# A change to a kernel

A Trainium2 kernel in raw Bass. Each change is traced through the code before it is run; then its result is given, and at the end why.

## The inputs

From the reference program:

~~~python
kernel_name = 'mk_sandwich_d1_jaxref_r8_e0248d'
_drawn_inputs = setup_inputs
def setup_inputs(seed: int=0):
    np.random.seed(seed)
    _w = jnp.asarray
    def _L0_attn_setup():
        import jax, jax.numpy as jnp
        import numpy as np
        B, T, C = (4, 512, 128)
        key = jax.random.key(seed)
        ks = jax.random.split(key, 6)
        s = 1.0 / np.sqrt(C)
        x = jax.random.normal(ks[0], (B, T, C), dtype=jnp.float32)
        Wi = jax.random.uniform(ks[1], (C, C), jnp.float32, -s, s)
        bi = jax.random.uniform(ks[2], (C,), jnp.float32, -s, s)
        Wr = jax.random.uniform(ks[3], (C, C), jnp.float32, -s, s)
        br = jax.random.uniform(ks[4], (C,), jnp.float32, -s, s)
        cap_lambda = jax.random.uniform(ks[5], (1,), jnp.float32, 0.9, 0.999)
        return {'x': x, 'Wi': Wi, 'bi': bi, 'Wr': Wr, 'br': br, 'cap_lambda': cap_lambda}
    _L0_attn_in = _L0_attn_setup()
    def _L0_ffn_setup():
        import jax, jax.numpy as jnp
        import numpy as np
        E = 32
        K = 4
        H = 128
        I = 96
        ROUTED_SCALING_FACTOR = 1.0
        key = jax.random.key(seed)
        k0, k1, k2, k3, k4, k5 = jax.random.split(key, 6)
        return {'hidden_states': jax.random.normal(k0, (1, 256, H), jnp.float32), 'gate_w': jax.random.normal(k1, (E, H), jnp.float32) * 0.02, 'w1': jax.random.normal(k2, (E, H, I), jnp.float32) * 0.02, 'w3': jax.random.normal(k3, (E, H, I), jnp.float32) * 0.02, 'w2': jax.random.normal(k4, (E, I, H), jnp.float32) * 0.02, 'e_bias': jax.random.normal(k5, (E,), jnp.float32) * 0.02}
    _L0_ffn_in = _L0_ffn_setup()
    _d = {'L0_attn_x': _L0_attn_in['x'], 'L0_attn_Wi': _L0_attn_in['Wi'], 'L0_attn_bi': _L0_attn_in['bi'], 'L0_attn_Wr': _L0_attn_in['Wr'], 'L0_attn_br': _L0_attn_in['br'], 'L0_attn_cap_lambda': _L0_attn_in['cap_lambda'], 'L0_ffn_gate_w': _L0_ffn_in['gate_w'], 'L0_ffn_w1': _L0_ffn_in['w1'], 'L0_ffn_w3': _L0_ffn_in['w3'], 'L0_ffn_w2': _L0_ffn_in['w2'], 'L0_ffn_e_bias': _L0_ffn_in['e_bias']}
    _x0 = _d['L0_attn_x']
    _d['L0_attn_x'] = jax.random.normal(jax.random.fold_in(jax.random.key(seed), 1), (16, 256, 128), dtype=_x0.dtype)
    del _x0
    return _d
def setup_inputs(seed=0):
    import zlib
    import numpy as np
    out = dict(_drawn_inputs(seed))
    spreads = {}
    factors = {'L0_attn_br': 4.451}
    for name, (base, spread) in spreads.items():
        noise = np.random.default_rng([zlib.crc32(name.encode()), seed]).standard_normal(out[name].shape)
        drawn = base * np.exp(spread * noise) if base else spread * noise
        out[name] = jnp.asarray(drawn.astype(out[name].dtype))
    for name, factor in factors.items():
        out[name] = (out[name] * factor).astype(out[name].dtype)
    return out
~~~

## The kernel

This version passes the check below. Parts that the changes do not touch are left out, as marked.

~~~python
from contextlib import ExitStack
import concourse.bass as bass
from concourse import mybir
ALU = mybir.AluOpType
ACT = mybir.ActivationFunctionType
AX_X = mybir.AxisListType.X
F32 = mybir.dt.float32
F16 = mybir.dt.float16
U32 = mybir.dt.uint32
I32 = mybir.dt.int32
P = 128
EPS = 1e-5
K = 4
GT = 4
HALVES = 2
SLOTS = 8
BODY = SLOTS // 2
ROUND = 2.0 ** 23
def sandwich_kernel(nc: bass.Bass, x, Wi, bi, Wr, br, cap, gate_w, w1, w3, w2, e_bias, out, xs, ys):
    B, T, C = x.shape
    E, _, I = w1.shape
    TILES = B * T // P
    G = TILES // GT
    GH = G // HALVES
    TH = TILES // HALVES
    GC = GT * P
    SEQ = T
    REGION = TH * P + P
    MAX_BLOCKS = ys[0].shape[0] // P
    FIXED = TH * K // 2 - BODY
    EX = E + 1
# ... lines 32 to 34 left out
    with ExitStack() as ctx:
        def sb(name, shape, dt=F32):
            return ctx.enter_context(nc.sbuf_tensor(name, shape, dt))
        def sem(name):
            return ctx.enter_context(nc.semaphore(name))
        bank = [ctx.enter_context(nc.psum_tensor(f"bank{i}", [P, 512], F32)) for i in range(8)]
        ps_xnT, ps_zi, ps_zr, ps_h, ps_x2T, ps_logit, ps_pos, ps_tab = bank
        ps_xbT, ps_gu, ps_aT, ps_y = (bank[2 * i:2 * i + 2] for i in range(4))
        wi_raw, wr_raw, gate_raw = sb("wi_raw", [P, C]), sb("wr_raw", [P, C]), sb("gate_raw", [E, C])
        wiT, wrT, gateT = sb("wiT", [C, P]), sb("wrT", [C, P]), sb("gateT", [C, E])
        w13, w2s = sb("w13", [C, E, 2, I]), sb("w2s", [I, E, C])
        bias_i, bias_r, decay = sb("bias_i", [P, 1]), sb("bias_r", [P, 1]), sb("decay", [P, 6])
        ebias, ebias_half = sb("ebias", [P, E]), sb("ebias_half", [P, E])
        ident, zeros, eps_c = sb("ident", [P, P]), sb("zeros", [P, P]), sb("eps_c", [P, 1])
        before, ones = sb("before", [P, P], F16), sb("ones", [P, P], F16)
        base_f, base = sb("base_f", [P, E]), sb("base", [P, E], F16)
        tri, in_total = sb("tri", [EX, EX], F16), sb("in_total", [EX, 1], F16)
        round_up, region_c, expert_c = sb("round_up", [EX, 1]), sb("region_c", [EX, 1]), sb("expert_c", [EX, 1])
        block_no, block_row, ones_ex = sb("block_no", [EX, P]), sb("block_row", [1, P]), sb("ones_ex", [EX, P])
        x_sb, xn2_all = sb("x_sb", [P, TILES, C]), sb("xn2_all", [P, TILES, C])
        row_xs, row_ys = sb("row_xs", [P, TILES, K], U32), sb("row_ys", [P, TILES, K], U32)
        val_all, top_rows = sb("val_all", [P, TILES, E]), sb("top_rows", [P, TILES, 8])
        th_all, wt_all = sb("th_all", [P, TILES, E]), sb("wt_all", [P, TILES, K])
# ... lines 58 to 66 left out
        PAD = 4
        biased, left = sb("biased", [P, GT, E + PAD]), sb("left", [P, GT, E + PAD])
        top = sb("top", [P, GT, 2, 8])
        mask = sb("mask", [P, GT, E], F16)
        seen = [sb(f"seen{h}", [P, EX], F16) for h in range(HALVES)]
        quot, nblk, upto = sb("quot", [EX, 1]), sb("nblk", [EX, 1], F16), sb("upto", [EX, 1])
        first, cnt_row, unpack = sb("first", [EX, 1]), sb("cnt_row", [EX, 1]), sb("unpack", [EX, 1])
        below, owner, spread = sb("below", [EX, P]), sb("owner", [EX, P]), sb("spread", [EX, EX])
        steps_f = sb("steps_f", [1, 1])
        unpack_all = [sb(f"unpack_all{h}", [P, E]) for h in range(HALVES)]
        expert_of = [sb(f"expert_of{h}", [1, P], I32) for h in range(HALVES)]
        row_of = [sb(f"row_of{h}", [1, P], I32) for h in range(HALVES)]
# ... lines 79 to 99 left out
        pe_zi, pe_zr, a_ti, a_tr, a_at, a_at2, a_bq, v_gated, v_gx, v_scan, pe_h = (sem(n) for n in (
            "pe_zi", "pe_zr", "a_ti", "a_tr", "a_at", "a_at2", "a_bq", "v_gated", "v_gx", "v_scan", "pe_h"))
        v_sth, v_varh, a_stdh, v_rstdh, v_shifth, a_hn, v_x1 = (sem(n) for n in (
            "v_sth", "v_varh", "a_stdh", "v_rstdh", "v_shifth", "a_hn", "v_x1"))
        v_st2, v_var2, a_std2, v_rstd2, v_xn2, pe_x2T, a_x2T, pe_logit, a_th = (sem(n) for n in (
            "v_st2", "v_var2", "a_std2", "v_rstd2", "v_xn2", "pe_x2T", "a_x2T", "pe_logit", "a_th"))
        v_biased, v_top, v_left, v_mask, pe_pos, v_val, v_seen, v_rowf, v_row = (sem(n) for n in (
            "v_biased", "v_top", "v_left", "v_mask", "pe_pos", "v_val", "v_seen", "v_rowf", "v_row"))
        pe_cnt, v_nblk, pe_cum, v_owner, pe_tab, v_tab = (sem(n) for n in (
            "pe_cnt", "v_nblk", "pe_cum", "v_owner", "pe_tab", "v_tab"))
        v_quot, v_upto = sem("v_quot"), sem("v_upto")
        v_ysm, v_ysv, v_yst, v_ysrow = sem("v_ysm"), sem("v_ysv"), sem("v_yst"), sem("v_ysrow")
        v_weigh, v_wt = sem("v_weigh"), sem("v_wt")
# ... lines 113 to 122 left out
        def ge(eng, s, n):
            if not isinstance(n, int) or n > 0:
                eng.wait_ge(s, n)
        def wait_apart(eng, s, n):
            if not isinstance(n, int):
                eng.to_reg(n)
            eng.wait_ge(s_const, 2)
            eng.wait_ge(s, n)
        def real(g):
            return 0 <= g < G
        def tile(t):
            return x_sb[:, t, :]
        def steps_value(eng, h):
            eng.wait_ge(v_tab, h + 1)
            return eng.value_load(steps_of[h][0:1, 0:1], min_val=TH * K // SLOTS - 3, max_val=MAX_BLOCKS // SLOTS - 3)
        def rows_loader(eng, name, n):
            regs = [eng.alloc_register(f"{name}{i}") for i in range(n)]
            def load(table, at, top):
                eng.load(regs, table[0:1, bass.ds(at, n)])
                return [eng.snap(r, min_val=0, max_val=top) for r in regs]
            return load
        def stages(t=5, left=-1):
            return [n <= t and n > left for n in range(6)]
# ... lines 146 to 148 left out
            def load_x(g):
                sp.dma_start(x_sb[:, g * GT:(g + 1) * GT, :], x_rows[:, g * GT:(g + 1) * GT, :]).then_inc(s_x[g], 16)
# ... lines 151 to 179 left out
                def load(r, u):
                    sp.dma_start(xb[:, u, :], xs[h][bass.ds(r, P), :]).then_inc(s_xb[h][u], 16)
                def step(q):
                    rows = eight(row_of[h], q * SLOTS + SLOTS, top)
                    for i in range(BODY):
                        sp.wait_ge(b_xT[h], q * BODY + i + 1)
                        for u in (2 * i, 2 * i + 1):
                            load(rows[u], u)
# ... lines 188 to 263 left out
        def _(act):
            def norm(out, source, rstd, shift):
                for j in range(GT):
                    ins = act.activation(out[:, j, :], source(j), ACT.Identity, bias=shift[:, j:j + 1], scale=rstd[:, j:j + 1])
                return ins
            def step(s):
                a, b, c, e = s + 1, s, s - 1, s - 2
                if real(a):
                    act.wait_ge(v_var1, a + 1)
                    act.activation(std1[:], mv1[:, :, 1], ACT.Sqrt, bias=eps_c[:]).then_inc(a_std1, 1)
                if real(c):
                    act.wait_ge(v_varh, c + 1)
                    act.activation(stdh[:], mvh[:, :, 1], ACT.Sqrt, bias=eps_c[:]).then_inc(a_stdh, 1)
                if real(b):
                    act.wait_ge(pe_zr, b + 1)
                    act.activation(tr[:], ps_zr[:], ACT.Tanh, bias=bias_r[:], scale=0.5).then_inc(a_tr, 1)
                if real(e):
                    act.wait_ge(pe_logit, e + 1)
                    act.activation(th_all[:, e * GT:(e + 1) * GT, :].rearrange("p j e -> p (j e)"), ps_logit[:, 0:GT * E],
                                   ACT.Tanh, scale=0.5).then_inc(a_th, 1)
                if real(c):
                    act.wait_ge(v_shifth, c + 1)
                    ge(act, v_x1, c)
                    norm(hn, lambda j: ps_h[:, j * P:(j + 1) * P], rstdh, shifth).then_inc(a_hn, 1)
                if real(b):
                    act.wait_ge(a_tr, b + 1)
                    ge(act, v_scan, b)
                    act.activation(at[:], tr[:], ACT.Exp, bias=decay[:, 5:6], scale=decay[:, 5:6]).then_inc(a_at, 1)
                    act.wait_ge(pe_zi, b + 1)
                    act.activation(ti[:], ps_zi[:], ACT.Tanh, bias=bias_i[:], scale=0.5).then_inc(a_ti, 1)
                    act.wait_ge(a_at, b + 1)
                    act.activation(at2[:], at[:], ACT.Square).then_inc(a_at2, 1)
                    act.wait_ge(a_at2, b + 1)
                    act.activation(bq[:], at2[:], ACT.Sqrt, bias=decay[:, 4:5], scale=-0.25).then_inc(a_bq, 1)
                if real(c):
                    act.wait_ge(v_var2, c + 1)
                    act.activation(std2[:], mv2[:, :, 1], ACT.Sqrt, bias=eps_c[:]).then_inc(a_std2, 1)
                if real(a):
                    act.wait_ge(v_shift1, a + 1)
                    ge(act, pe_xnT, a)
                    norm(xn, lambda j: tile(a * GT + j), rstd1, shift1).then_inc(a_xn, 1)
                    act.wait_ge(pe_xnT, a + 1)
                    ge(act, v_gated, a)
                    ge(act, pe_zi, a)
                    act.copy(xnT[:], ps_xnT[:]).then_inc(a_xnT, 1)
                if real(c):
                    act.wait_ge(pe_x2T, c + 1)
                    ge(act, pe_logit, c)
                    act.copy(xn2T[:], ps_x2T[:]).then_inc(a_x2T, 1)
# ... lines 313 to 324 left out
            act.wait_ge(v_decay, 1)
            for s in range(G + 2):
                step(s)
            most = [steps_value(act, h) for h in range(HALVES)]
            act.preload_act_table(ACT.Silu)
            def slot(h, t, i, on):
                p = i % 2
                o = 1 - p
                if on[0]:
                    act.wait_ge(b_xT[h], t + 1)
                    act.copy(xbT[:, p, :, :].rearrange("c b t -> c (b t)"), ps_xbT[p][:, 0:2 * P]).then_inc(b_xc[h], 1)
                if on[1]:
                    act.wait_ge(b_gu[h], t)
                    act.activation(silu[:, o, :, :], ps_gu[o][:, 0:4 * I].rearrange(
                        "t (b w i) -> t b w i", b=2, w=2)[:, :, 0, :], ACT.Silu).then_inc(b_silu[h], 1)
                if on[2]:
                    act.wait_ge(b_aT[h], t - 1)
                    act.copy(aT[:, p, :, :].rearrange("i b t -> i (b t)"), ps_aT[p][0:I, 0:2 * P]).then_inc(b_aTc[h], 1)
                if on[4]:
                    act.wait_ge(b_yc[h], t - 3)
                    act.dma_start(ys[h][bass.ds((t - 4) * (2 * P), 2 * P), :].rearrange("(b p) c -> p b c", p=P),
                                  yb[:, i, :, :]).then_inc(s_ys[h][i], 16)
            for h in range(HALVES):
                for t in range(FIXED):
                    slot(h, t, t % BODY, stages(t))
                with act.Fori(FIXED // BODY - 1, most[h] + 2) as q:
                    for i in range(BODY):
# ... lines 352 to 382 left out
        def _(dve):
            def bn(source, st):
                for j in range(GT):
                    ins = dve.bn_stats(st[:, j, :], source(j))
                return ins
            def aggregate(st, mv):
                for j in range(GT):
                    ins = dve.bn_aggr(mv[:, j, :], st[:, j, :])
                return ins
            def shift(out, mv, r):
                return dve.scalar_tensor_tensor(out=out[:], in0=mv[:, :, 0], scalar=-1.0, in1=r[:], op0=ALU.mult, op1=ALU.mult)
            def step(s):
                a, b, c, e = s + 1, s, s - 1, s - 2
                eh = int(e >= GH)
                if real(c):
                    dve.wait_ge(pe_h, c + 1)
                    bn(lambda j: ps_h[:, j * P:(j + 1) * P], sth).then_inc(v_sth, 1)
# ... lines 400 to 418 left out
                    dve.wait_ge(v_rstdh, c + 1)
                    shift(shifth, mvh, rstdh).then_inc(v_shifth, 1)
                if real(e):
                    dve.wait_ge(a_th, e + 1)
                    dve.scalar_tensor_tensor(out=biased[:, :, 0:E], in0=th_all[:, e * GT:(e + 1) * GT, :], scalar=0.5,
                                             in1=ebias_half[:].unsqueeze(1).to_broadcast([P, GT, E]),
                                             op0=ALU.mult, op1=ALU.add).then_inc(v_biased, 1)
                    dve.wait_ge(v_biased, e + 1)
                    for j in range(GT):
                        ins = dve.max(top[:, j, 0, :], biased[:, j, 0:E])
                    ins.then_inc(v_top, 1)
                if real(c):
                    dve.wait_ge(a_hn, c + 1)
                    dve.tensor_tensor(x_sb[:, c * GT:(c + 1) * GT, :], x_sb[:, c * GT:(c + 1) * GT, :], hn[:],
                                      ALU.add).then_inc(v_x1, 1)
                if real(c):
                    dve.wait_ge(v_x1, c + 1)
                    bn(lambda j: tile(c * GT + j), st2).then_inc(v_st2, 1)
                if real(e):
                    dve.wait_ge(v_top, e + 1)
                    for j in range(GT):
                        ins = dve.match_replace(left[:, j, :], top[:, j, :, 0:K], biased[:, j, :], -3e38)
                    ins.then_inc(v_left, 1)
                if real(c):
                    dve.wait_ge(v_st2, c + 1)
                    aggregate(st2, mv2).then_inc(v_var2, 1)
                if real(b):
                    dve.wait_ge(a_ti, b + 1)
                    dve.scalar_tensor_tensor(out=gated[:], in0=ti[:], scalar=1.0, in1=xnT[:],
                                             op0=ALU.add, op1=ALU.mult).then_inc(v_gated, 1)
                if real(e):
                    dve.wait_ge(v_left, e + 1)
                    dve.tensor_tensor(mask[:], left[:, :, 0:E], biased[:, :, 0:E], ALU.not_equal).then_inc(v_mask, 1)
                if real(b):
                    dve.wait_ge(a_bq, b + 1)
                    dve.wait_ge(v_gated, b + 1)
                    dve.tensor_tensor(gx[:], bq[:], gated[:], ALU.mult).then_inc(v_gx, 1)
                if real(c):
                    dve.wait_ge(a_std2, c + 1)
# ... lines 458 to 469 left out
                                                ALU.subtract, ALU.mult)
                    ins.then_inc(v_xn2, 1)
                if real(e):
                    dve.wait_ge(pe_pos, e + 1)
                    dve.tensor_tensor(val_all[:, e * GT:(e + 1) * GT, :], ps_pos[:, 0:GT * E].rearrange("p (j e) -> p j e", j=GT),
                                      mask[:], ALU.mult).then_inc(v_val, 1)
                    with nc.allow_low_precision(reason="128ths of counts up to 2048 are exact"):
                        dve.tensor_scalar(seen[eh][:, 0:E], ps_pos[:, GT * E:(GT + 1) * E], 1.0 / P, None,
                                          ALU.mult).then_inc(v_seen, 1)
                    dve.wait_ge(v_val, e + 1)
                    for j in range(e * GT, (e + 1) * GT):
                        ins = dve.max(top_rows[:, j, :], val_all[:, j, :])
                    ins.then_inc(v_rowf, 1)
                    dve.wait_ge(v_rowf, e + 1)
                    dve.tensor_copy(row_xs[:, e * GT:(e + 1) * GT, :], top_rows[:, e * GT:(e + 1) * GT, 0:K]).then_inc(v_row, 1)
            def tables(h, part):
                if part == 0:
                    dve.wait_ge(pe_cnt, h + 1)
                    dve.tensor_scalar(quot[:], ps_tab[0:EX, 0:1], round_up[:], 1.0 / P, ALU.add, ALU.mult).then_inc(v_quot, 1)
                    dve.tensor_tensor(cnt_row[:], ps_tab[0:EX, 0:1], region_c[:], ALU.add)
                    dve.wait_ge(v_quot, h + 1)
                    dve.tensor_scalar(nblk[:], quot[:], ROUND, -ROUND, ALU.add, ALU.add).then_inc(v_nblk, 1)
                if part == 1:
                    dve.wait_ge(pe_cum, h + 1)
                    dve.tensor_copy(upto[:], ps_tab[0:EX, 1:2])
                    dve.tensor_tensor(first[:], ps_tab[0:EX, 1:2], nblk[:], ALU.subtract)
                    dve.scalar_tensor_tensor(out=unpack[:], in0=ps_tab[0:EX, 1:2], scalar=-float(P), in1=cnt_row[:],
                                             op0=ALU.mult, op1=ALU.add)
                    dve.tensor_scalar(steps_f[:], ps_tab[0:1, 2:3], SLOTS / 2 - 0.5, 1.0 / SLOTS, ALU.add,
                                      ALU.mult).then_inc(v_upto, 1)
                    dve.wait_ge(v_upto, 2 * h + 1)
                    dve.tensor_scalar(below[:], block_no[:], upto[:], None, ALU.is_lt)
                    dve.tensor_scalar(spread[:], ident[0:EX, 0:EX], unpack[:], None, ALU.mult)
                    dve.tensor_scalar(steps_of[h][:], steps_f[:], ROUND, -ROUND - 3.0, ALU.add, ALU.add).then_inc(v_upto, 1)
                    dve.wait_ge(v_upto, 2 * h + 2)
                    dve.scalar_tensor_tensor(out=owner[:], in0=block_no[:], scalar=first[:], in1=below[:],
                                             op0=ALU.is_ge, op1=ALU.mult).then_inc(v_owner, 1)
                if part == 2:
                    dve.wait_ge(pe_tab, h + 1)
                    dve.tensor_copy(expert_of[h][:], ps_tab[0:1, P:2 * P])
                    dve.tensor_tensor(row_of[h][:], ps_tab[0:1, 2 * P:3 * P], block_row[:], ALU.add)
                    dve.tensor_copy(unpack_all[h][:], ps_tab[:, 3 * P:3 * P + E]).then_inc(v_tab, 1)
            def packed_rows(h, part):
                tiles = slice(h * TH, (h + 1) * TH)
                if part == 0:
                    dve.wait_ge(v_tab, h + 1)
                    dve.scalar_tensor_tensor(out=ys_shift[:], in0=val_all[:, tiles, :], scalar=0.0,
                                             in1=unpack_all[h][:].unsqueeze(1).to_broadcast([P, TH, E]),
                                             op0=ALU.is_gt, op1=ALU.mult).then_inc(v_ysm, 1)
                if part == 1:
                    dve.wait_ge(v_ysm, h + 1)
                    dve.tensor_tensor(ys_shift[:], val_all[:, tiles, :], ys_shift[:], ALU.subtract).then_inc(v_ysv, 1)
                if part in (2, 3, 4, 5):
                    dve.wait_ge(v_ysv, h + 1)
                    for j in range((part - 2) * GT, (part - 1) * GT):
                        ins = dve.max(ys_top[:, j, :], ys_shift[:, j, :])
                    ins.then_inc(v_yst, 1)
                if part == 6:
                    dve.wait_ge(v_yst, 4 * h + 4)
                    dve.tensor_copy(row_ys[:, tiles, :], ys_top[:, :, 0:K]).then_inc(v_ysrow, 1)
            def weigh(g, part):
                tiles = slice(g * GT, (g + 1) * GT)
                if part == 0:
                    dve.wait_ge(v_row, g + 1)
                    dve.tensor_tensor(hot[:], val_all[:, tiles, :].unsqueeze(2).to_broadcast([P, GT, K, E]),
                                      top_rows[:, tiles, 0:K].unsqueeze(3).to_broadcast([P, GT, K, E]),
                                      ALU.is_equal).then_inc(v_weigh, 1)
                if part == 1:
                    dve.wait_ge(v_weigh, 6 * g + 1)
                    dve.tensor_tensor(picked[:], hot[:], th_all[:, tiles, :].unsqueeze(2).to_broadcast([P, GT, K, E]),
                                      ALU.mult).then_inc(v_weigh, 1)
                if part == 2:
                    dve.wait_ge(v_weigh, 6 * g + 2)
                    dve.tensor_reduce(wsel[:], picked[:], AX_X, ALU.add).then_inc(v_weigh, 1)
                if part == 3:
                    dve.wait_ge(v_weigh, 6 * g + 3)
                    dve.tensor_scalar(wscore[:], wsel[:], 0.5, 0.5, ALU.mult, ALU.add).then_inc(v_weigh, 1)
                if part == 4:
                    dve.wait_ge(v_weigh, 6 * g + 4)
                    dve.tensor_reduce(wsum[:], wscore[:], AX_X, ALU.add).then_inc(v_weigh, 1)
                if part == 5:
                    dve.wait_ge(v_weigh, 6 * g + 5)
                    dve.reciprocal(winv[:], wsum[:]).then_inc(v_weigh, 1)
                if part == 6:
                    dve.wait_ge(v_weigh, 6 * g + 6)
                    dve.tensor_tensor(wt_all[:, tiles, :], wscore[:], winv[:].unsqueeze(2).to_broadcast([P, GT, K]),
                                      ALU.mult).then_inc(v_wt, 1)
            step(-2)
            dve.wait_ge(s_setT, 1)
            dve.tensor_copy(wiT[:], ps_tab[:, 0:P])
            dve.tensor_copy(wrT[:], ps_tab[:, P:2 * P])
            dve.tensor_copy(gateT[:], ps_tab[:, 2 * P:2 * P + E]).then_inc(s_wT, 1)
            dve.memset(decay[:, 4:5], 0.25)
            dve.wait_ge(a_soft, 3)
            dve.scalar_tensor_tensor(out=decay[:, 1:2], in0=decay[:, 0:1], scalar=0.0, in1=decay[:, 3:4],
                                     op0=ALU.max, op1=ALU.add).then_inc(v_ebias, 1)
            dve.wait_ge(v_ebias, 1)
            dve.tensor_scalar(decay[:, 5:6], decay[:, 1:2], -4.0, None, ALU.mult).then_inc(v_decay, 1)
            dve.wait_ge(s_const, 2)
            step(-1)
            dve.wait_ge(s_ebias, 16)
            dve.tensor_scalar(ebias_half[:], ebias[:], 0.5, None, ALU.add).then_inc(v_ebias, 1)
            for s in range(G + 2):
                step(s)
                if GH + 2 <= s < GH + 5:
                    tables(0, s - GH - 2)
            for part in range(3):
                tables(1, part)
            most = [steps_value(dve, h) for h in range(HALVES)]
            def slot(h, t, stored, i, on):
                o = 1 - i % 2
                if on[1]:
                    dve.wait_ge(b_silu[h], t)
                    dve.tensor_tensor(act_a[:, o, :, :], silu[:, o, :, :], ps_gu[o][:, 0:4 * I].rearrange(
                        "t (b w i) -> t b w i", b=2, w=2)[:, :, 1, :], ALU.mult).then_inc(b_act[h], 1)
                if on[3]:
                    dve.wait_ge(b_y[h], t - 2)
                    ge(dve, s_ys[h][(i + 1) % BODY], stored * 16)
                    dve.tensor_copy(yb[:, (i + 1) % BODY, :, :].rearrange("t b c -> t (b c)"),
                                    ps_y[o][:, 0:2 * P]).then_inc(b_yc[h], 1)
            def aside(h, t):
                if 5 <= t < 12:
                    packed_rows(h, t - 5)
                if 12 <= t < 12 + 4 * GH:
                    n = (t - 12) % 4
                    for part in ((n,) if n < 3 else range(3, 7)):
                        weigh(h * GH + (t - 12) // 4, part)
            for h in range(HALVES):
                for t in range(FIXED):
                    if h and 3 <= t < 3 + BODY:
                        wait_apart(dve, s_ys[0][t - 3], most[0] * 16 + 48)
                    slot(h, t, max(0, (t - 7) // BODY + 1), t % BODY, stages(t))
                    aside(h, t)
# ... lines 603 to 607 left out
            def inverse(g):
                dve.wait_ge(c_std, g + 1)
                dve.reciprocal(rstd3[:, g % 2, :], std3[:, g % 2, :]).then_inc(c_rstd, 1)
            def shift_last(g):
                dve.wait_ge(c_rstd, g + 1)
                dve.scalar_tensor_tensor(out=shift3[:, g % 2, :], in0=mv3[:, g % 2, :, 0], scalar=-1.0,
                                         in1=rstd3[:, g % 2, :], op0=ALU.mult, op1=ALU.mult).then_inc(c_shift, 1)
            def add_last(g):
                dve.wait_ge(a_last, g + 1)
                dve.tensor_tensor(x_sb[:, g * GT:(g + 1) * GT, :], mix[g % 3][:], x_sb[:, g * GT:(g + 1) * GT, :],
                                  ALU.add).then_inc(c_fin, 1)
# ... lines 619 to 648 left out
        def _(pe):
# ... lines 650 to 654 left out
            pe.wait_ge(s_gate, 16)
            pe.transpose(ps_tab[:, 2 * P:2 * P + E], gate_raw[:], ident[0:E, 0:E]).then_inc(s_setT, 1)
            def positions(g):
                h = g // GH
                pe.wait_ge(v_mask, g + 1)
                ge(pe, v_val, g)
                if g % GH:
                    pe.wait_ge(v_seen, g)
                rows = ps_pos[:, 0:(GT + 1) * E].rearrange("p (j e) -> p j e", e=E)
                pe.matmul(rows, ones[:], seen[h][:, 0:E].unsqueeze(1).to_broadcast([P, GT + 1, E]), start=True, stop=False)
                for i in range(GT):
                    pe.matmul(rows[:, i + 1:GT + 1, :], ones[:], mask[:, i:i + 1, :].to_broadcast([P, GT - i, E]),
                              start=False, stop=False)
                pe.matmul(rows[:, 0:GT, :], ones[:], base[:].unsqueeze(1).to_broadcast([P, GT, E]), start=False, stop=False)
                ins = pe.matmul(rows[:, 0:GT, :], before[:], mask[:], start=False, stop=True)
                ins.then_inc(pe_pos, 1)
            def step(s):
                a, b, c, e = s + 1, s, s - 1, s - 2
                if real(b):
                    pe.wait_ge(a_xnT, b + 1)
                    ge(pe, a_ti, b)
                    pe.matmul(ps_zi[:], wiT[:], xnT[:], start=True, stop=True).then_inc(pe_zi, 1)
                if real(e):
                    positions(e)
                if real(a):
                    pe.wait_ge(a_xn, a + 1)
                    ge(pe, a_xnT, a)
                    for j in range(GT):
                        ins = pe.transpose(ps_xnT[:, j * P:(j + 1) * P], xn[:, j, :], ident[:])
                    ins.then_inc(pe_xnT, 1)
                if real(b):
                    pe.wait_ge(v_scan, b + 1)
                    ge(pe, a_hn, b)
                    for j in range(GT):
                        ins = pe.transpose(ps_h[:, j * P:(j + 1) * P], hT[:, j * P:(j + 1) * P], ident[:])
                    ins.then_inc(pe_h, 1)
                if real(c):
                    pe.wait_ge(v_xn2, c + 1)
                    ge(pe, a_x2T, c)
                    for j in range(GT):
                        ins = pe.transpose(ps_x2T[:, j * P:(j + 1) * P], xn2_all[:, c * GT + j, :], ident[:])
                    ins.then_inc(pe_x2T, 1)
                if real(a):
                    if a == 0:
                        pe.wait_ge(s_wT, 1)
                    pe.wait_ge(a_xnT, a + 1)
                    ge(pe, a_tr, a)
                    pe.matmul(ps_zr[:], wrT[:], xnT[:], start=True, stop=True).then_inc(pe_zr, 1)
                if real(c):
                    pe.wait_ge(a_x2T, c + 1)
                    ge(pe, a_th, c)
                    for j in range(GT):
                        ins = pe.matmul(ps_logit[:, j * E:(j + 1) * E], xn2T[:, j * P:(j + 1) * P], gateT[:],
                                        start=True, stop=True)
                    ins.then_inc(pe_logit, 1)
            def tables(h, part):
                if part == 0:
                    pe.wait_ge(v_seen, (h + 1) * GH)
                    if h:
                        pe.wait_ge(v_tab, h)
                    pe.matmul(ps_tab[0:EX, 0:1], seen[h][:], ones[:, 0:1], start=True, stop=True).then_inc(pe_cnt, 1)
                if part == 1:
                    pe.wait_ge(v_nblk, h + 1)
                    pe.matmul(ps_tab[0:EX, 1:2], tri[:], nblk[:], start=True, stop=True)
                    pe.matmul(ps_tab[0:1, 2:3], nblk[:], in_total[:], start=True, stop=True).then_inc(pe_cum, 1)
                if part == 2:
                    pe.wait_ge(v_owner, h + 1)
                    pe.matmul(ps_tab[0:1, P:2 * P], expert_c[:], owner[:], start=True, stop=True)
                    pe.matmul(ps_tab[0:1, 2 * P:3 * P], unpack[:], owner[:], start=True, stop=True)
                    pe.matmul(ps_tab[:, 3 * P:3 * P + EX], ones_ex[:], spread[:], start=True, stop=True).then_inc(pe_tab, 1)
            for s in range(-1, G + 2):
                step(s)
                if GH + 1 <= s < GH + 4:
                    tables(0, s - GH - 1)
            for part in range(3):
                tables(1, part)
            pe.wait_ge(s_wexp, 48)
            experts = [[pe.alloc_register(f"expert{i}_{b}") for b in range(2)] for i in range(BODY)]
            most = [steps_value(pe, h) for h in range(HALVES)]
            def expert(i, b):
                return pe.snap(experts[i % BODY][b], min_val=0, max_val=E - 1)
            def slot(h, t, q, i, on):
                p = i % 2
                o = 1 - p
                if on[0]:
                    for b in range(2):
                        pe.wait_ge(s_xb[h][2 * i + b], q * 16 + 16)
                        ins = pe.transpose(ps_xbT[p][:, b * P:(b + 1) * P], xb[:, 2 * i + b, :], ident[:])
                    ins.then_inc(b_xT[h], 1)
                if on[1]:
                    pe.wait_ge(b_xc[h], t)
                    for b in range(2):
                        ins = pe.matmul(ps_gu[o][:, b * 2 * I:(b + 1) * 2 * I], xbT[:, o, b, :],
                                        w13[:, bass.ds(expert(i - 1, b), 1), :, :].rearrange("c a w i -> c (a w i)"),
                                        start=True, stop=True)
                    ins.then_inc(b_gu[h], 1)
                if on[0]:
                    pe.load(experts[i % BODY], expert_of[h][0:1, bass.ds(t * 2, 2)])
                if on[2]:
                    pe.wait_ge(b_act[h], t - 1)
                    for b in range(2):
                        ins = pe.transpose(ps_aT[p][0:I, b * P:(b + 1) * P], act_a[:, p, b, :], ident[:])
                    ins.then_inc(b_aT[h], 1)
                if on[3]:
                    pe.wait_ge(b_aTc[h], t - 2)
                    if on[5]:
                        pe.wait_ge(b_yc[h], t - 4)
                    for b in range(2):
                        ins = pe.matmul(ps_y[o][:, b * P:(b + 1) * P], aT[:, o, b, :],
                                        w2s[:, bass.ds(expert(i - 3, b), 1), :].rearrange("i a c -> i (a c)"),
                                        start=True, stop=True)
                    ins.then_inc(b_y[h], 1)
            for h in range(HALVES):
                for t in range(FIXED):
                    if h and t == 3:
                        wait_apart(pe, b_yc[0], most[0] * BODY + 3 * BODY)
                    slot(h, t, t // BODY, t % BODY, stages(t))
                with pe.Fori(FIXED // BODY - 1, most[h] + 2) as q:
# ... lines 773 to 776 left out
_INS = ["L0_attn_x", "L0_attn_Wi", "L0_attn_bi", "L0_attn_Wr", "L0_attn_br", "L0_attn_cap_lambda",
        "L0_ffn_gate_w", "L0_ffn_w1", "L0_ffn_w3", "L0_ffn_w2", "L0_ffn_e_bias"]
def kernel(**inputs):
# ... lines 780 to 785 left out
    for name in _INS:
        a = _np.ascontiguousarray(inputs[name])
        arrays[f"in_{name}_dram"] = a
        args.append(nc.dram_tensor(f"in_{name}_dram", a.shape, _mybir.dt.from_np(a.dtype), kind="ExternalInput").ap())
# ... lines 790 to 792 left out
    args.append(nc.dram_tensor("out_0_dram", shape, fp32, kind="ExternalOutput").ap())
    tokens = shape[0] * shape[1] // HALVES
    blocks = -(-(tokens * K // P + experts - 1) // SLOTS) * SLOTS
    for kind, rows in (("xs", (experts + 1) * (tokens + P)), ("ys", blocks * P)):
        args.append([nc.dram_tensor(f"{kind}{h}_dram", (rows, shape[2]), fp32, kind="Internal").ap() for h in range(HALVES)])
# ... lines 798 to 801 left out
~~~

## The check

Each version is built for the chip and then run in the instruction-level simulator with its race detector on. The run must end, and the outputs must be finite and agree with the reference within bounds. A version can fail by a data race, a semaphore race, a deadlock, NaN or inf, wrong values, a read of memory that it has not written, or a refusal by the build. The simulator fills memory that was never written with NaN and refuses most reads of bytes that still belong to an earlier tile.

## Change 1, to the kernel above

~~~diff
--- before.py
+++ after.py
@@ -40,6 +40,10 @@
         bank = [ctx.enter_context(nc.psum_tensor(f"bank{i}", [P, 512], F32)) for i in range(8)]
         ps_xnT, ps_zi, ps_zr, ps_h, ps_x2T, ps_logit, ps_pos, ps_tab = bank
         ps_xbT, ps_gu, ps_aT, ps_y = (bank[2 * i:2 * i + 2] for i in range(4))
+        rows_at = ps_pos[:, 2 * P:2 * P + (GT + 1) * E].rearrange("p (j e) -> p j e", e=E)
+        small_at = [ps_tab[:, 0:3], ps_pos[:, 3 * P + 64:3 * P + 67]]
+        spread_at = [ps_tab[:, 3 * P:3 * P + EX], ps_pos[:, 3 * P + 72:3 * P + 72 + EX]]
+        owner_at, moved_at = [ps_tab[0:1, P:2 * P], ps_tab[0:1, 2 * P:3 * P]], [ps_tab[0:1, 2 * P:3 * P], ps_tab[0:1, 3 * P:4 * P]]
         wi_raw, wr_raw, gate_raw = sb("wi_raw", [P, C]), sb("wr_raw", [P, C]), sb("gate_raw", [E, C])
         wiT, wrT, gateT = sb("wiT", [C, P]), sb("wrT", [C, P]), sb("gateT", [C, E])
         w13, w2s = sb("w13", [C, E, 2, I]), sb("w2s", [I, E, C])
@@ -105,8 +109,8 @@
             "v_st2", "v_var2", "a_std2", "v_rstd2", "v_xn2", "pe_x2T", "a_x2T", "pe_logit", "a_th"))
         v_biased, v_top, v_left, v_mask, pe_pos, v_val, v_seen, v_rowf, v_row = (sem(n) for n in (
             "v_biased", "v_top", "v_left", "v_mask", "pe_pos", "v_val", "v_seen", "v_rowf", "v_row"))
-        pe_cnt, v_nblk, pe_cum, v_owner, pe_tab, v_tab = (sem(n) for n in (
-            "pe_cnt", "v_nblk", "pe_cum", "v_owner", "pe_tab", "v_tab"))
+        pe_cnt, v_nblk, pe_cum, v_owner, pe_tab, pe_own, v_tab, v_unpack = (sem(n) for n in (
+            "pe_cnt", "v_nblk", "pe_cum", "v_owner", "pe_tab", "pe_own", "v_tab", "v_unpack"))
         v_quot, v_upto = sem("v_quot"), sem("v_upto")
         v_ysm, v_ysv, v_yst, v_ysrow = sem("v_ysm"), sem("v_ysv"), sem("v_yst"), sem("v_ysrow")
         v_weigh, v_wt = sem("v_weigh"), sem("v_wt")
@@ -325,7 +329,7 @@
             act.wait_ge(v_decay, 1)
             for s in range(G + 2):
                 step(s)
-            most = [steps_value(act, h) for h in range(HALVES)]
+            most = [steps_value(act, 0)]
             act.preload_act_table(ACT.Silu)
             def slot(h, t, i, on):
                 p = i % 2
@@ -345,6 +349,8 @@
                     act.dma_start(ys[h][bass.ds((t - 4) * (2 * P), 2 * P), :].rearrange("(b p) c -> p b c", p=P),
                                   yb[:, i, :, :]).then_inc(s_ys[h][i], 16)
             for h in range(HALVES):
+                if h:
+                    most.append(steps_value(act, 1))
                 for t in range(FIXED):
                     slot(h, t, t % BODY, stages(t))
                 with act.Fori(FIXED // BODY - 1, most[h] + 2) as q:
@@ -391,9 +397,38 @@
                 return ins
             def shift(out, mv, r):
                 return dve.scalar_tensor_tensor(out=out[:], in0=mv[:, :, 0], scalar=-1.0, in1=r[:], op0=ALU.mult, op1=ALU.mult)
+            def best(e):
+                dve.wait_ge(a_th, e + 1)
+                dve.scalar_tensor_tensor(out=biased[:, :, 0:E], in0=th_all[:, e * GT:(e + 1) * GT, :], scalar=0.5,
+                                         in1=ebias_half[:].unsqueeze(1).to_broadcast([P, GT, E]),
+                                         op0=ALU.mult, op1=ALU.add).then_inc(v_biased, 1)
+                dve.wait_ge(v_biased, e + 1)
+                for j in range(GT):
+                    ins = dve.max(top[:, j, 0, :], biased[:, j, 0:E])
+                ins.then_inc(v_top, 1)
+            def take_out(e):
+                dve.wait_ge(v_top, e + 1)
+                for j in range(GT):
+                    ins = dve.match_replace(left[:, j, :], top[:, j, :, 0:K], biased[:, j, :], -3e38)
+                ins.then_inc(v_left, 1)
+            def chosen(e):
+                dve.wait_ge(v_left, e + 1)
+                dve.tensor_tensor(mask[:], left[:, :, 0:E], biased[:, :, 0:E], ALU.not_equal).then_inc(v_mask, 1)
+            def rows(e):
+                eh = int(e >= GH)
+                dve.wait_ge(pe_pos, e + 1)
+                dve.tensor_tensor(val_all[:, e * GT:(e + 1) * GT, :], rows_at[:, 0:GT, :], mask[:], ALU.mult).then_inc(v_val, 1)
+                with nc.allow_low_precision(reason="128ths of counts up to 2048 are exact"):
+                    dve.tensor_scalar(seen[eh][:, 0:E], rows_at[:, GT, :], 1.0 / P, None, ALU.mult).then_inc(v_seen, 1)
+            def rows_cast(e):
+                dve.wait_ge(v_val, e + 1)
+                for j in range(e * GT, (e + 1) * GT):
+                    ins = dve.max(top_rows[:, j, :], val_all[:, j, :])
+                ins.then_inc(v_rowf, 1)
+                dve.wait_ge(v_rowf, e + 1)
+                dve.tensor_copy(row_xs[:, e * GT:(e + 1) * GT, :], top_rows[:, e * GT:(e + 1) * GT, 0:K]).then_inc(v_row, 1)
             def step(s):
                 a, b, c, e = s + 1, s, s - 1, s - 2
-                eh = int(e >= GH)
                 if real(c):
                     dve.wait_ge(pe_h, c + 1)
                     bn(lambda j: ps_h[:, j * P:(j + 1) * P], sth).then_inc(v_sth, 1)
@@ -419,14 +454,7 @@
                     dve.wait_ge(v_rstdh, c + 1)
                     shift(shifth, mvh, rstdh).then_inc(v_shifth, 1)
                 if real(e):
-                    dve.wait_ge(a_th, e + 1)
-                    dve.scalar_tensor_tensor(out=biased[:, :, 0:E], in0=th_all[:, e * GT:(e + 1) * GT, :], scalar=0.5,
-                                             in1=ebias_half[:].unsqueeze(1).to_broadcast([P, GT, E]),
-                                             op0=ALU.mult, op1=ALU.add).then_inc(v_biased, 1)
-                    dve.wait_ge(v_biased, e + 1)
-                    for j in range(GT):
-                        ins = dve.max(top[:, j, 0, :], biased[:, j, 0:E])
-                    ins.then_inc(v_top, 1)
+                    best(e)
                 if real(c):
                     dve.wait_ge(a_hn, c + 1)
                     dve.tensor_tensor(x_sb[:, c * GT:(c + 1) * GT, :], x_sb[:, c * GT:(c + 1) * GT, :], hn[:],
@@ -435,10 +463,7 @@
                     dve.wait_ge(v_x1, c + 1)
                     bn(lambda j: tile(c * GT + j), st2).then_inc(v_st2, 1)
                 if real(e):
-                    dve.wait_ge(v_top, e + 1)
-                    for j in range(GT):
-                        ins = dve.match_replace(left[:, j, :], top[:, j, :, 0:K], biased[:, j, :], -3e38)
-                    ins.then_inc(v_left, 1)
+                    take_out(e)
                 if real(c):
                     dve.wait_ge(v_st2, c + 1)
                     aggregate(st2, mv2).then_inc(v_var2, 1)
@@ -447,8 +472,7 @@
                     dve.scalar_tensor_tensor(out=gated[:], in0=ti[:], scalar=1.0, in1=xnT[:],
                                              op0=ALU.add, op1=ALU.mult).then_inc(v_gated, 1)
                 if real(e):
-                    dve.wait_ge(v_left, e + 1)
-                    dve.tensor_tensor(mask[:], left[:, :, 0:E], biased[:, :, 0:E], ALU.not_equal).then_inc(v_mask, 1)
+                    chosen(e)
                 if real(b):
                     dve.wait_ge(a_bq, b + 1)
                     dve.wait_ge(v_gated, b + 1)
@@ -470,32 +494,22 @@
                                                 ALU.subtract, ALU.mult)
                     ins.then_inc(v_xn2, 1)
                 if real(e):
-                    dve.wait_ge(pe_pos, e + 1)
-                    dve.tensor_tensor(val_all[:, e * GT:(e + 1) * GT, :], ps_pos[:, 0:GT * E].rearrange("p (j e) -> p j e", j=GT),
-                                      mask[:], ALU.mult).then_inc(v_val, 1)
-                    with nc.allow_low_precision(reason="128ths of counts up to 2048 are exact"):
-                        dve.tensor_scalar(seen[eh][:, 0:E], ps_pos[:, GT * E:(GT + 1) * E], 1.0 / P, None,
-                                          ALU.mult).then_inc(v_seen, 1)
-                    dve.wait_ge(v_val, e + 1)
-                    for j in range(e * GT, (e + 1) * GT):
-                        ins = dve.max(top_rows[:, j, :], val_all[:, j, :])
-                    ins.then_inc(v_rowf, 1)
-                    dve.wait_ge(v_rowf, e + 1)
-                    dve.tensor_copy(row_xs[:, e * GT:(e + 1) * GT, :], top_rows[:, e * GT:(e + 1) * GT, 0:K]).then_inc(v_row, 1)
+                    rows(e)
+                    rows_cast(e)
             def tables(h, part):
                 if part == 0:
                     dve.wait_ge(pe_cnt, h + 1)
-                    dve.tensor_scalar(quot[:], ps_tab[0:EX, 0:1], round_up[:], 1.0 / P, ALU.add, ALU.mult).then_inc(v_quot, 1)
-                    dve.tensor_tensor(cnt_row[:], ps_tab[0:EX, 0:1], region_c[:], ALU.add)
+                    dve.tensor_scalar(quot[:], small_at[h][0:EX, 0:1], round_up[:], 1.0 / P, ALU.add, ALU.mult).then_inc(v_quot, 1)
+                    dve.tensor_tensor(cnt_row[:], small_at[h][0:EX, 0:1], region_c[:], ALU.add)
                     dve.wait_ge(v_quot, h + 1)
                     dve.tensor_scalar(nblk[:], quot[:], ROUND, -ROUND, ALU.add, ALU.add).then_inc(v_nblk, 1)
                 if part == 1:
                     dve.wait_ge(pe_cum, h + 1)
-                    dve.tensor_copy(upto[:], ps_tab[0:EX, 1:2])
-                    dve.tensor_tensor(first[:], ps_tab[0:EX, 1:2], nblk[:], ALU.subtract)
-                    dve.scalar_tensor_tensor(out=unpack[:], in0=ps_tab[0:EX, 1:2], scalar=-float(P), in1=cnt_row[:],
+                    dve.tensor_copy(upto[:], small_at[h][0:EX, 1:2])
+                    dve.tensor_tensor(first[:], small_at[h][0:EX, 1:2], nblk[:], ALU.subtract)
+                    dve.scalar_tensor_tensor(out=unpack[:], in0=small_at[h][0:EX, 1:2], scalar=-float(P), in1=cnt_row[:],
                                              op0=ALU.mult, op1=ALU.add)
-                    dve.tensor_scalar(steps_f[:], ps_tab[0:1, 2:3], SLOTS / 2 - 0.5, 1.0 / SLOTS, ALU.add,
+                    dve.tensor_scalar(steps_f[:], small_at[h][0:1, 2:3], SLOTS / 2 - 0.5, 1.0 / SLOTS, ALU.add,
                                       ALU.mult).then_inc(v_upto, 1)
                     dve.wait_ge(v_upto, 2 * h + 1)
                     dve.tensor_scalar(below[:], block_no[:], upto[:], None, ALU.is_lt)
@@ -506,13 +520,15 @@
                                              op0=ALU.is_ge, op1=ALU.mult).then_inc(v_owner, 1)
                 if part == 2:
                     dve.wait_ge(pe_tab, h + 1)
-                    dve.tensor_copy(expert_of[h][:], ps_tab[0:1, P:2 * P])
-                    dve.tensor_tensor(row_of[h][:], ps_tab[0:1, 2 * P:3 * P], block_row[:], ALU.add)
-                    dve.tensor_copy(unpack_all[h][:], ps_tab[:, 3 * P:3 * P + E]).then_inc(v_tab, 1)
+                    dve.tensor_copy(unpack_all[h][:], spread_at[h][:, 0:E]).then_inc(v_unpack, 1)
+                if part == 3:
+                    dve.wait_ge(pe_own, h + 1)
+                    dve.tensor_copy(expert_of[h][:], owner_at[h])
+                    dve.tensor_tensor(row_of[h][:], moved_at[h], block_row[:], ALU.add).then_inc(v_tab, 1)
             def packed_rows(h, part):
                 tiles = slice(h * TH, (h + 1) * TH)
                 if part == 0:
-                    dve.wait_ge(v_tab, h + 1)
+                    dve.wait_ge(v_unpack, h + 1)
                     dve.scalar_tensor_tensor(out=ys_shift[:], in0=val_all[:, tiles, :], scalar=0.0,
                                              in1=unpack_all[h][:].unsqueeze(1).to_broadcast([P, TH, E]),
                                              op0=ALU.is_gt, op1=ALU.mult).then_inc(v_ysm, 1)
@@ -569,13 +585,12 @@
             step(-1)
             dve.wait_ge(s_ebias, 16)
             dve.tensor_scalar(ebias_half[:], ebias[:], 0.5, None, ALU.add).then_inc(v_ebias, 1)
-            for s in range(G + 2):
+            for s in range(G + 1):
                 step(s)
                 if GH + 2 <= s < GH + 5:
                     tables(0, s - GH - 2)
-            for part in range(3):
-                tables(1, part)
-            most = [steps_value(dve, h) for h in range(HALVES)]
+            tables(0, 3)
+            most = [steps_value(dve, 0)]
             def slot(h, t, stored, i, on):
                 o = 1 - i % 2
                 if on[1]:
@@ -585,16 +600,44 @@
                 if on[3]:
                     dve.wait_ge(b_y[h], t - 2)
                     ge(dve, s_ys[h][(i + 1) % BODY], stored * 16)
+                    if h == 0 and isinstance(t, int):
+                        ahead(t)
                     dve.tensor_copy(yb[:, (i + 1) % BODY, :, :].rearrange("t b c -> t (b c)"),
                                     ps_y[o][:, 0:2 * P]).then_inc(b_yc[h], 1)
+            def weights(n):
+                for part in ((n % 4,) if n % 4 < 3 else range(3, 7)):
+                    weigh(n // 4, part)
+            def ahead(t):
+                if t == 3:
+                    rows(G - 1)
+                if t in (5, 7, 9):
+                    tables(1, (t - 5) // 2)
+                if t == 10:
+                    tables(1, 3)
             def aside(h, t):
-                if 5 <= t < 12:
-                    packed_rows(h, t - 5)
-                if 12 <= t < 12 + 4 * GH:
-                    n = (t - 12) % 4
-                    for part in ((n,) if n < 3 else range(3, 7)):
-                        weigh(h * GH + (t - 12) // 4, part)
+                if h:
+                    if t < 6:
+                        packed_rows(1, t + 1)
+                    elif t < 4 * G - 9:
+                        weights(t + 9)
+                elif t == 0:
+                    best(G - 1)
+                elif t == 1:
+                    take_out(G - 1)
+                    chosen(G - 1)
+                elif t == 2:
+                    packed_rows(0, 0)
+                elif t == 3:
+                    rows_cast(G - 1)
+                elif t < 10:
+                    packed_rows(0, t - 3)
+                elif t == 12:
+                    packed_rows(1, 0)
+                elif t > 12:
+                    weights(t - 13)
             for h in range(HALVES):
+                if h:
+                    most.append(steps_value(dve, 1))
                 for t in range(FIXED):
                     if h and 3 <= t < 3 + BODY:
                         wait_apart(dve, s_ys[0][t - 3], most[0] * 16 + 48)
@@ -660,7 +703,7 @@
                 ge(pe, v_val, g)
                 if g % GH:
                     pe.wait_ge(v_seen, g)
-                rows = ps_pos[:, 0:(GT + 1) * E].rearrange("p (j e) -> p j e", e=E)
+                rows = rows_at
                 pe.matmul(rows, ones[:], seen[h][:, 0:E].unsqueeze(1).to_broadcast([P, GT + 1, E]), start=True, stop=False)
                 for i in range(GT):
                     pe.matmul(rows[:, i + 1:GT + 1, :], ones[:], mask[:, i:i + 1, :].to_broadcast([P, GT - i, E]),
@@ -710,27 +753,38 @@
             def tables(h, part):
                 if part == 0:
                     pe.wait_ge(v_seen, (h + 1) * GH)
-                    if h:
-                        pe.wait_ge(v_tab, h)
-                    pe.matmul(ps_tab[0:EX, 0:1], seen[h][:], ones[:, 0:1], start=True, stop=True).then_inc(pe_cnt, 1)
+                    pe.matmul(small_at[h][0:EX, 0:1], seen[h][:], ones[:, 0:1], start=True, stop=True).then_inc(pe_cnt, 1)
                 if part == 1:
                     pe.wait_ge(v_nblk, h + 1)
-                    pe.matmul(ps_tab[0:EX, 1:2], tri[:], nblk[:], start=True, stop=True)
-                    pe.matmul(ps_tab[0:1, 2:3], nblk[:], in_total[:], start=True, stop=True).then_inc(pe_cum, 1)
+                    pe.matmul(small_at[h][0:EX, 1:2], tri[:], nblk[:], start=True, stop=True)
+                    pe.matmul(small_at[h][0:1, 2:3], nblk[:], in_total[:], start=True, stop=True).then_inc(pe_cum, 1)
                 if part == 2:
                     pe.wait_ge(v_owner, h + 1)
-                    pe.matmul(ps_tab[0:1, P:2 * P], expert_c[:], owner[:], start=True, stop=True)
-                    pe.matmul(ps_tab[0:1, 2 * P:3 * P], unpack[:], owner[:], start=True, stop=True)
-                    pe.matmul(ps_tab[:, 3 * P:3 * P + EX], ones_ex[:], spread[:], start=True, stop=True).then_inc(pe_tab, 1)
-            for s in range(-1, G + 2):
+                    pe.matmul(spread_at[h], ones_ex[:], spread[:], start=True, stop=True).then_inc(pe_tab, 1)
+                if part == 3:
+                    pe.wait_ge(v_unpack, h + 1)
+                    pe.matmul(owner_at[h], expert_c[:], owner[:], start=True, stop=True)
+                    pe.matmul(moved_at[h], unpack[:], owner[:], start=True, stop=True).then_inc(pe_own, 1)
+            for s in range(-1, G + 1):
                 step(s)
                 if GH + 1 <= s < GH + 4:
                     tables(0, s - GH - 1)
-            for part in range(3):
-                tables(1, part)
+            tables(0, 3)
+            def ahead(t):
+                if t == 3:
+                    positions(G - 1)
+                if t in (5, 7, 9):
+                    tables(1, (t - 5) // 2)
+                if t == 10:
+                    tables(1, 3)
+            pe.wait_ge(a_ti, G)
+            pe.wait_ge(a_tr, G)
+            pe.wait_ge(a_hn, G)
+            pe.wait_ge(a_th, G)
+            pe.wait_ge(v_tab, 1)
             pe.wait_ge(s_wexp, 48)
             experts = [[pe.alloc_register(f"expert{i}_{b}") for b in range(2)] for i in range(BODY)]
-            most = [steps_value(pe, h) for h in range(HALVES)]
+            most = [steps_value(pe, 0)]
             def expert(i, b):
                 return pe.snap(experts[i % BODY][b], min_val=0, max_val=E - 1)
             def slot(h, t, q, i, on):
@@ -759,12 +813,16 @@
                     pe.wait_ge(b_aTc[h], t - 2)
                     if on[5]:
                         pe.wait_ge(b_yc[h], t - 4)
+                    if h == 0 and isinstance(t, int):
+                        ahead(t)
                     for b in range(2):
                         ins = pe.matmul(ps_y[o][:, b * P:(b + 1) * P], aT[:, o, b, :],
                                         w2s[:, bass.ds(expert(i - 3, b), 1), :].rearrange("i a c -> i (a c)"),
                                         start=True, stop=True)
                     ins.then_inc(b_y[h], 1)
             for h in range(HALVES):
+                if h:
+                    most.append(steps_value(pe, 1))
                 for t in range(FIXED):
                     if h and t == 3:
                         wait_apart(pe, b_yc[0], most[0] * BODY + 3 * BODY)
~~~

### Trace

1. Hunks in order.
- Bank views: `rows_at` = bank 6 columns 256:416. `small_at` = bank 7 0:3 and bank 6 448:451. `spread_at` = bank 7 384:417 and bank 6 456:489. `owner_at` = bank 7 128:256 and 256:384. `moved_at` = bank 7 256:384 and 384:512.
- Semaphores `pe_own` and `v_unpack` are added.
- ACT: `most` takes half 0 first and half 1 at the start of h=1.
- DVE: `step` is split into `best`, `take_out`, `chosen`, `rows`, `rows_cast`. `tables` uses the new views and gains part 3. `packed_rows` part 0 waits on `v_unpack`.
- DVE loop: `range(G + 1)`. Group 7's routing and half 1's tables move into the slots of half 0 through `ahead` and `aside`.
- PE: `positions` writes `rows_at`; `tables` is split; the wait on `v_tab` for h=1 goes; the loop is one step shorter; `ahead` and five waits are added.

2. Sizes. B*T = 4096, so TILES=32, G=8, GH=4, TH=16, FIXED = 16*4/2-4 = 28, E=32, EX=33. `ps_y[0]` is bank 6 columns 0:256 and `ps_y[1]` is bank 7 columns 0:256. The highest column used is 512 in bank 7 and 489 in bank 6. In bank 6 `rows_at`, `small_at[1]`, `spread_at[1]` and `ps_y[0]` are disjoint. Bank 7's `owner_at[1]` and `moved_at[1]` lie above 256, clear of `ps_y[1]`.

3. Does the shorter loop drop any work besides group 7's routing? At s=9: a=10, b=9, c=8, e=7, and only e is real. PE would have run `positions(7)` and DVE the routing. ACT keeps `range(G + 2)`, so its step 9 still yields `a_th`=8. PE's step 8 (c=7) makes `pe_logit`=8. DVE's table parts 0, 1, 2 fall at s=6, 7, 8 and PE's at 5, 6, 7, all inside. Nothing is lost.

4. Half 0's tables. PE part 3 waits `v_unpack, 1`, given by DVE part 2 at s=8, which waits `pe_tab, 1` from PE's s=7. DVE part 3 waits `pe_own, 1`, then raises `v_tab` to 1. No wait points backwards. In bank 7 each PE write follows the preceding DVE read: part 1 after `v_nblk`, part 2 after `v_owner`, part 3 after `v_unpack`.

5. Entry to the slots: are the old readers of the banks finished?
- Bank 0: `xnT` was already consumed under the `a_xnT` waits.
- Bank 1: `a_ti` ≥ 8. Bank 2: `a_tr` ≥ 8. Bank 3: `a_hn` ≥ 8, and that follows DVE's statistics through `v_shifth`.
- Bank 4: PE's logits waited for `a_x2T` = 8. Bank 5: `a_th` ≥ 8.
- Bank 7: `pe.wait_ge(v_tab, 1)`.
- Bank 6: `positions(7)` waits `v_val` ≥ 7 and, since 7%4=3, `v_seen` ≥ 7, so both reads of group 6 are over.

6. t=3: can DVE read bank 6 while PE writes it? PE runs `positions(7)`, then `ps_y[0]` in bank 6 (i=3, p=1, o=0), then raises `b_y` to 1. DVE first waits `b_y[h], t - 2` = 1, then does `rows(7)` and the copy. So its reads start after both writes. PE's next bank-6 write is t=5, behind `b_yc` ≥ 1, which comes from the copy issued after `rows(7)` in DVE's FIFO. Of banks 6 and 7, PE at t=4 writes bank 7 only. The `wait_ge` on `b_y` placed before `ahead(t)` closes this.

7. t=5, 7, 9 in bank 6. PE waits `b_yc` ≥ 1, 3, 5 before `ahead`; those are DVE's copies at t=3, 5, 7, after that slot's reads. Part 0 also waits `v_seen` ≥ 8 (DVE t=3), part 1 `v_nblk` ≥ 2 (DVE t=5), part 2 `v_owner` ≥ 2 (DVE t=7). DVE's reads sit behind `b_y` = 3, 5, 7, after PE's table and y writes of that slot.
At t=10 (o=1, bank 7) PE waits `b_yc` ≥ 6, the copy of t=8, and `v_unpack` ≥ 2 from DVE's t=9, issued after `b_y` = 7 from PE's own t=9. DVE's t=10 waits `b_y` = 8 and reads; PE's t=12 waits `b_yc` ≥ 8, that slot's copy. There is no cycle and no overlap.

8. Does `start=True` in a shared bank spoil an accumulation? The Trainium skill's PSUM page says `first_mm` clears the written bits, not the data, over bank and quadrants. The matmuls of `positions(7)` run consecutively, with `ps_y` issued after the last one. Every other group in these banks is a single matmul, apart from those of the earlier `positions`, whose matmuls also run consecutively. Values stay until read.

9. Shared scratch after the removed `v_tab` wait. Half 1's DVE part 0 writes `nblk` after `pe_cnt` ≥ 2; PE finishes matmuls in order, so half 0's reads of `nblk`, `owner`, `unpack`, `spread` are over. They were over earlier too, as DVE waited `pe_own, 1`. `seen[1]` is rewritten by `rows(7)` only after `pe_pos` = 8, when PE has read it.

10. Group 7 on DVE. `best(7)` in `aside(0,0)` waits `a_th` 8; `take_out` and `chosen` follow at t=1, giving `v_mask` = 8 before PE's t=3. `mask` was last read by PE for `pe_pos` = 7 and by DVE before `v_val` = 7, both already waited on. `rows_cast(7)` at t=3 gives `v_row` = 8. The split leaves no printed use of `eh` in `step`; part of `step` is left out.

11. `packed_rows`: half 0 parts 0, 1..6 run at t=2, 4..9. Half 1 part 0 at t=12 needs `v_unpack` = 2 (t=9), and rewrites `ys_shift` after part 6's `v_yst` ≥ 4 wait. Parts 1..6 run at h=1, t=0..5. The `v_yst` target 8 is met.
`weights`: h=0, t=13..27 give n=0..14; h=1, t=6..22 give n=15..31. All 32 run once, ending at group 7 part 6, with `v_weigh` targets in sequence.

12. Half 1's trip count. ACT, DVE and PE now call `steps_value(.., 1)` at h=1, waiting `v_tab` ≥ 2 from DVE's t=10. `steps_of[1]` was written at t=7. Had they still asked before half 0, DVE's own slot would have been needed first. `wait_apart` uses `most[0]`, present in the list. `expert_of[1]` is read by PE after that same wait.

13. SP also needs half 0 before `v_tab` = 2 exists. The lines where it takes its trip count, before `def load`, are left out. The printed `load` is indented one level deeper than `load_x` and closes over `xs[h]` and `s_xb[h]`, consistent with a per-half body. No guess is made about the rest, nor about the gather queue, `blocks` and `combine`.

14. Operands: every new PSUM access is by PE writes or DVE reads with one PSUM input, fp32. `isinstance(t, int)` keeps `ahead` out of the hardware loop. `allow_low_precision` moved along with `seen`.

15. Weighing. The riskiest new access is DVE's read of `rows_at` in bank 6 beside `ps_y[0]`, closed by `dve.wait_ge(b_y[h], t - 2)` in front and PE's `b_yc[h], t - 4` behind. No printed line yields a fault. The residual risk is a deadlock if an unprinted queue needs `v_tab` = 2 before half 0. The forecast is a pass.

Verdict before the run: it passes the check (chance of passing: 82 in 100).

### Result

The version passed the check. It also gave the right result on a Trainium2 chip.

## Why change 1 passed

A near version failed with a data race:

~~~text
PsumBankConflict: PSUM bank conflict (core 0): PE WRITE(bank7) and the earlier DVE READ(bank7) both use PSUM bank 7, partitions 0-31, and nothing orders them: the earlier instruction is DVE instruction #442 and engine PE is only synchronized with DVE instructions through #434.
Prior Instruction I-3064 : DVE TensorCopy wait:S[pe_tab]>=1 out=[dt.float32@unpack_all0_set:[[32, 128], [1, 32]]] in=[dt.float32@bank7_set+384:[[512, 128], [1, 32]]]  update:S[v_unpack]++1
[cut]
~~~

From that version to this one:

~~~diff
--- before.py
+++ after.py
@@ -619,6 +619,6 @@
                     if t < 6:
                         packed_rows(1, t + 1)
-                    elif t < 4 * G - 8:
-                        weights(t + 8)
+                    elif t < 4 * G - 9:
+                        weights(t + 9)
                 elif t == 0:
                     best(G - 1)
@@ -763,4 +763,5 @@
                     pe.matmul(spread_at[h], ones_ex[:], spread[:], start=True, stop=True).then_inc(pe_tab, 1)
                 if part == 3:
+                    pe.wait_ge(v_unpack, h + 1)
                     pe.matmul(owner_at[h], expert_c[:], owner[:], start=True, stop=True)
                     pe.matmul(moved_at[h], unpack[:], owner[:], start=True, stop=True).then_inc(pe_own, 1)
~~~

The exposed spot is bank 7 between parts 2 and 3 of half 0's tables. DVE part 2 copies `spread_at[0]` (columns 384:416) into `unpack_all[0]`; PE part 3 then writes `owner_at[0]` (128:256) and `moved_at[0]` (256:384). The columns differ but the bank is one.

`pe.wait_ge(v_unpack, h + 1)` keeps it right, since that copy itself increments `v_unpack`. The near version lacked it. Its message names I-3064, the DVE TensorCopy into `unpack_all0` from bank7+384, as the earlier read, DVE instruction #442, with PE synchronized only through #434. The PE write is cut from the message; it is likely the `owner_at[0]` matmul.

The deciding rule is that two engines must not use one PSUM bank on the same partitions unordered. The message applies it, and the Trainium skill's PSUM page states it per bank and quadrant, disjoint columns included. The passing version ran right on a chip; no chip run of the near version is shown.

In the kernel before the change, part 2 held all three matmuls, with the `spread` one last carrying `pe_tab`. No table matmul followed DVE's part 2 copies except half 1's, behind `pe.wait_ge(v_tab, h)`. Splitting off part 3 created the need for the new wait.

The trace in hindsight. The forecast was right. Step 4 decided it: it puts PE's part 3 after `v_unpack`, the order that the near version lacked. Step 7 repeats this at t=10 with `v_unpack` ≥ 2. Recounts agree: `b_yc` targets 1, 3 and 5 at t=5, 7 and 9 match the copies of t=3, 5 and 7, and `weights` covers n=0..14, then 15..31, 32 in all. Step 15 names bank 6 as riskiest; the near failure was in bank 7. Step 13 rested on left-out SP lines and left a deadlock open; the completed run settles that doubt, as it does the unseen part of `step` in step 10.

To carry over. When a block of PE writes to one PSUM bank is split so that some come after another engine's read of that bank in the same quadrant, check that the later writes are ordered behind that read, as by a wait on a semaphore incremented by that read or by a later compute instruction of its engine, even where the columns are disjoint.
